# A change to a kernel

A Trainium2 kernel in raw Bass. Each change is traced through the code before it is run; then its result is given, and at the end why.

## The inputs

From the reference program:

~~~python
kernel_name = 'mk_conv_attn_hybrid_d4_conv_nchw512_r4_17d616'
~~~

The reference program's inputs, by name, type and shape:

~~~text
x: float32 [8, 128, 16, 16]
L0_conv_Wb: float32 [16, 128]
L0_conv_Wc: float32 [16, 128]
L0_conv_Wd: float32 [128, 128]
L0_conv_gamma: float32 [1]
L1_conv_W_qkv: float32 [384, 128]
L1_conv_b_qkv: float32 [384]
L1_conv_W_proj: float32 [128, 128]
L1_conv_b_proj: float32 [128]
L2_ffn_Wg: float32 [128, 8]
L2_ffn_W1: float32 [8, 128, 512]
L2_ffn_b1: float32 [8, 512]
L2_ffn_W2: float32 [8, 512, 128]
L2_ffn_b2: float32 [8, 128]
L3_attn_rope_cos: float32 [512, 16]
L3_attn_rope_sin: float32 [512, 16]
L3_attn_W_q: float32 [128, 128]
L3_attn_W_k: float32 [128, 128]
L3_attn_W_v: float32 [128, 128]
L3_attn_W_o: float32 [128, 128]
L3_attn_q_norm_w: float32 [16]
L3_attn_k_norm_w: float32 [16]
L3_ffn_router: float32 [128, 8]
L3_ffn_shared_gate: float32 [128, 64]
L3_ffn_shared_up: float32 [128, 64]
L3_ffn_shared_down: float32 [64, 128]
L3_ffn_W_gate: float32 [8, 128, 64]
L3_ffn_W_up: float32 [8, 128, 64]
L3_ffn_W_down: float32 [8, 64, 128]
~~~

## The kernel

This version passes the check below. Parts that the changes do not touch are left out, as marked.

~~~python
from contextlib import ExitStack
import concourse.bass as bass
from concourse import mybir
from concourse.alu_op_type import AluOpType as ALU
F32 = mybir.dt.float32
BF16 = mybir.dt.bfloat16
I32 = mybir.dt.int32
U32 = mybir.dt.uint32
ACT = mybir.ActivationFunctionType
AX = mybir.AxisListType
P = 128
IMAGES = 8
N = 256
TOKENS = IMAGES * N
GROUPS = 4
W = TOKENS // GROUPS
TILES = W // P
PAIR = W // N
NT = N // P
HEADS, HD = 8, 16
SLOTS = 4
TURNED = 2 * SLOTS
ROWS = HD + 1
EXPERTS = 8
FF = 512
FT = EXPERTS * FF // P
EH = 64
# ... lines 28 to 40 stand in the diff
    def turn(self, i, steps):
        self.base, self.count = i * steps, 0
    def __call__(self, ins):
        ins.then_inc(self.sem, 1)
        self.count += 1
        self.eng.wait_ge(self.sem, self.base + self.count)
        if self.idle is not None:
            self.eng.sem_inc(self.idle, 1)
    def ended(self, steps):
        assert self.count == steps, f"a turn has {self.count} linked steps, not {steps}"
def kernel_body(nc, A, out):
    with ExitStack() as ctx:
        def sb(name, shape, dt=F32):
# ... lines 54 to 64 stand in the diff
        XN_T = sb("XN_T", [P, TOKENS])
        R_C = sb("R_C", [P, TOKENS])
        ident = sb("ident", [P, P])
        ones = sb("ones", [P, P])
        identb = sb("identb", [P, P], BF16)
# ... lines 70 to 90 left out
        Wo3 = sb("Wo3", [P, P])
# ... lines 92 to 95 left out
        router = sb("router", [P, EXPERTS])
        Wgate = sb("Wgate", [P, EXPERTS, EH])
        Wup = sb("Wup", [P, EXPERTS, EH])
        Wdown = sb("Wdown", [P, 4, P])
        Sgate = sb("Sgate", [P, EH])
        Sup = sb("Sup", [P, EH])
        Sdown = sb("Sdown", [EH, P])
        rows_f = sb("rows_f", [3 * EXPERTS, EXPERTS, EH])
        iota_i = sb("iota_i", [P, EXPERTS], I32)
        iota8 = sb("iota8", [P, EXPERTS])
        expert_rows = sb("expert_rows", [3 * EXPERTS, EXPERTS * EH], BF16)
# ... lines 107 to 113 left out
        shift = sb("shift", [P, TILES])
# ... lines 115 to 119 left out
        mv = sb("mv", [P, TILES, 2])
# ... lines 121 to 125 left out
        var = sb("var", [P, 2 * TILES * 2 * HEADS])
        rstd = sb("rstd", [P, 2 * TILES * 2 * HEADS])
        ntmp = sb("ntmp", [P, 2 * TILES * 2 * HEADS])
        top2 = sb("top2", [P, TOKENS // P, 8])
        gate = sb("gate", [P, 5, TOKENS // P])
        y_s = sb("y_s", [P, W])
        xT_s = y_s
        idle = sem("idle")
        X = A["x"].rearrange("b c h w -> c b (h w)")
        OUT = out.rearrange("b c h w -> c b (h w)")
        def hold(eng):
            eng.sem_inc(idle, 1)
        def rsqrt(on, link, a, n, fused=True):
            y, v, t = rstd[:, a:a + n], var[:, a:a + n], ntmp[:, a:a + n]
            if fused:
                for k in range(RSQRT):
                    newton_step(on, link, k, y, v, t)
                return
            newton_step(on, link, 0, y, v, t)
            for _ in range(3):
                link(on.tensor_tensor(t, y, y, ALU.mult))
                link(on.tensor_tensor(t, t, v, ALU.mult))
                link(on.tensor_scalar(t, t, -0.5, 1.5, ALU.mult, ALU.add))
                link(on.tensor_tensor(y, t, y, ALU.mult))
# ... lines 150 to 167 left out
        s_wcT, s_wck, s_wp, s_wT, s_wk, s_b2 = (local(n) for n in (
            "conv_weights_turned", "conv_weights_kept", "bias_rows_placed", "weights_turned", "weights_kept", "b2_steps"))
# ... lines 170 to 172 left out
        s_ri, s_rg, s_r, s_rT, s_rTk = (local("l0_" + n) for n in ("rinv", "rinv_gamma", "r", "rT", "rT_kept"))
        s_st, s_mv, s_sq, s_gm, s_gmk = (local("l0_" + n) for n in ("stats", "moments", "squares", "group_moments", "group_moments_kept"))
        s_rs, s_xn, s_link, s_w3 = local("l0_rstd"), local("l0_xn"), local("l0_pool_steps"), local("rope_steps")
        p_m, a_m, d_m = local("l1_projected"), local("l1_q_stored"), local("l1_kv_stored")
        PARTS = 3
# ... lines 178 to 188 left out
        PREP = tuple((k, kind, half) for k in range(GROUPS) for kind, half in ((0, 0), (1, 0), (0, 1), (1, 1), (2, 0)))
        PREP_BANK = (B_L1,) * 8 + (0, 6, 2, 3) * 3
        PREP_TURN = tuple(L_PREP + 2 * (m // MADE) + (m % MADE) // 3 for m in range(len(PREP)))
        FIRST_PREPS = 11
# ... lines 193 to 581 left out
        UNITS = IMAGES * HEADS
        BURSTS = UNITS // 2
        HALVES = IMAGES * 2
        RING_S, RING_T = 3, 2
        AT_T, AT_MT, AT_PV = 3, 2, 5
        WARM = 4
        AT_OT, AT_ON, AT_Y, AT_XN, AT_XT = 8, 9, 11, 15, 17
        class LateGroups:
            PARTS = tuple(range(FIRST_PREPS, len(PREP)))
            AT = (0, 0, 1, 1, 3, 5, 6, 7, 8)
            BANK = (3, 4, 5, 3) + (5,) * 5
            DRIVE = {2: 2, 3: 1}
            LAST_GROUP = GROUPS - 1
            def __init__(self):
                self.s_made, self.s_kept, self.s_kept_v = sem("l1_late_made"), sem("l1_late_kept"), sem("l1_late_v_kept")
                self.s_steps, self.s_rs, self.s_xn = sem("l1_late_steps"), sem("l1_late_rstd"), sem("l1_late_xn")
# ... lines 598 to 603 left out
            def pe(self, pe, s):
                if s == AT_T:
                    for b in (RING_S, RING_S + 1):
                        self.wait_kept(pe, [i for i in range(len(self.PARTS)) if self.BANK[i] == b and self.AT[i] < AT_T][-1])
# ... lines 608 to 641 left out
            def dve(self, dve, s):
                for i, m in enumerate(self.PARTS):
                    k, kind, half = PREP[m]
                    if self.AT[i] == s and kind == 2:
                        dve.wait_ge(self.s_made, i + 1)
                        nc.vector.tensor_tensor(vall[:, k * TILES:(k + 1) * TILES, :, 0:HD],
                                                bank[self.BANK[i]][:, :].rearrange("p (t h d) -> p t h d", t=TILES, d=HD),
                                                bv_all[:, None, :].rearrange("p o (h d) -> p o h d", d=HD).broadcast_to([P, TILES, HEADS, HD]),
                                                ALU.add).then_inc(self.s_kept_v, 1)
            def pool(self, pool):
# ... lines 652 to 658 stand in the diff
            s_y, s_r, s_mv, s_rs, s_xn, s_xT, s_done = (sem(name + n) for n in ("_y", "_r", "_moments", "_rstd", "_xn", "_xnT", "_done"))
            s_link, s_link_p, s_zero6 = sem(name + "_steps"), sem(name + "_pool_steps"), sem(name + "_rows_zero")
            s_warm = sem(name + "_array_driven")
            width = 2 * (KEYS if windowed else N)
            def image_at(s, lag):
                n = (s - lag) // 4
                return n if (s - lag) % 4 == 0 and 0 <= n < IMAGES else None
# ... lines 666 to 672 stand in the diff
                def _(pe):
                    def operands(u):
                        image, half, j = u // HEADS, u % HEADS // SLOTS, u % SLOTS
                        at = slice(image * N, (image + 1) * N)
                        return half, 32 * j, at
                    def scores(u, t):
                        half, row, at = operands(u)
# ... lines 680 to 735 left out
                    def values(g):
# ... lines 737 to 742 left out
                        for kt in range(NT):
                            for j in range(SLOTS):
# ... lines 745 to 747 left out
                                if not windowed:
                                    ins = nc.tensor.matmul(to, v, E[:, kt * N:(kt + 1) * N], start=(kt == 0), stop=(kt == NT - 1),
                                                           skip_group_check=True)
                                elif kt == 0:
                                    ins = nc.tensor.matmul(to[:, 0:KEYS], v, E[:, 0:KEYS], start=True, stop=False, skip_group_check=True)
                                else:
                                    ins = nc.tensor.matmul(to[:, P:N], v, E[:, KEYS + WIN:2 * KEYS], start=False, stop=True,
                                                           skip_group_check=True)
                        ins.then_inc(s_PV, 1)
# ... lines 757 to 763 stand in the diff
                            for t in range(NT):
                                ins = nc.tensor.transpose(bank[7][:, t * P:(t + 1) * P],
                                                          XN_T[:, n * N + t * P:n * N + (t + 1) * P], ident[:, :])
                            ins.then_inc(s_xT, 1)
# ... lines 768 to 805 left out
                        if (n := image_at(s, AT_Y)) is not None:
                            pe.wait_ge(s_oTs, n + 1)
                            pe.wait_ge(s_sh, min(2 * n + 5, HALVES))
                            for t in range(NT):
# ... lines 810 to 815 stand in the diff
                        if late is not None and s >= 1:
                            late.act(act, s - 1)
                        if (n := image_at(s, AT_OT)) is not None:
                            act.wait_ge(s_PV, 2 * n + 2)
# ... lines 820 to 829 stand in the diff
                                ins = nc.scalar.activation(XN_T[:, a:a + P], R[:, a:a + P], ACT.Identity,
                                                           bias=shift[:, c:c + 1], scale=rstd[:, c:c + 1])
                            ins.then_inc(s_xn, 1)
                        for u in (2 * (s - AT_T), 2 * (s - AT_T) + 1):
                            if 0 <= u < UNITS:
                                act.wait_ge(s_T, u + 1)
                                if u >= TURNED:
                                    act.wait_ge(s_PV, (u - TURNED) // SLOTS + 1)
                                nc.scalar.activation(ET_all[:, u % TURNED, 0:width], bank[RING_S + u % RING_T][:, 0:width],
                                                     ACT.Exp).then_inc(s_E, 1)
                        if (n := image_at(s, AT_ON)) is not None:
                            act.wait_ge(s_oT, n + 1)
# ... lines 842 to 850 stand in the diff
                        if g >= 2:
                            dve.wait_ge(s_MT, g - 1)
                        nc.vector.tensor_reduce(shiftpad[:, g % 2, :, u % SLOTS, HD],
                                                bank[u % RING_S][:, 0:width].rearrange("p (t k) -> p t k", t=NT),
                                                AX.X, ALU.max, negate=True).then_inc(s_nm, 1)
                    for s in range(LAST):
# ... lines 857 to 879 left out
                        if (n := image_at(s, AT_Y)) is not None:
# ... lines 881 to 883 left out
                            nc.vector.tensor_tensor(R[:, at], bank[7][:, 0:N], R[:, at], ALU.add).then_inc(s_r, 1)
                            dve.wait_ge(s_r, n + 1)
                            if n >= PAIR:
                                dve.wait_ge(s_rs, n - 1)
                            for t in range(NT):
                                ins = nc.vector.bn_stats(stats[:, c + t, :], R[:, n * N + t * P:n * N + (t + 1) * P])
                            link(ins)
# ... lines 891 to 902 stand in the diff
                            pool.wait_ge(s_xn, n - 1)
                        link(nc.gpsimd.tensor_scalar(var[:, a:a + NT], mv[:, a:a + NT, 1], 1e-5, None, ALU.add))
                        rsqrt(nc.gpsimd, link, a, NT, fused=False)
                        link(nc.gpsimd.tensor_tensor(shift[:, a:a + NT], mv[:, a:a + NT, 0], rstd[:, a:a + NT], ALU.mult))
                        nc.gpsimd.tensor_scalar(shift[:, a:a + NT], shift[:, a:a + NT], -1.0, None, ALU.mult).then_inc(s_rs, 1)
        attention("l1", False, Wp1, Qp1, Kp1, LateGroups())
        layer1.close()
        QK3 = ctx.enter_context(nc.sbuf_tensor("QK3", [P, 4, TOKENS], F32))
        layer2 = ctx.enter_context(ExitStack())
        def sb2(name, shape, dt=F32):
            return layer2.enter_context(nc.sbuf_tensor(name, shape, dt))
# ... lines 914 to 917 left out
        ALL = TOKENS // P
        s_S, s_nm, s_E, s_ET, s_ETs, s_O = (sem("l2_" + n) for n in ("scores", "negmax", "exp", "ET", "ET_stored", "O"))
        s_r, s_st, s_mv, s_rs, s_xn, s_xT, s_done = (sem("l2_" + n) for n in (
            "r", "stats", "moments", "rstd", "xn", "xnT", "done"))
        s_lg, s_gap, s_e, s_p, s_pb, s_pbs = (sem("l2_" + n) for n in (
# ... lines 923 to 928 stand in the diff
            def _(pe):
# ... lines 930 to 935 stand in the diff
                            a = s * N + t * P
                            ins = nc.tensor.matmul(bank[s % 2][:, t * N:(t + 1) * N], XN_C[:, a:a + P], XN_C[:, s * N:(s + 1) * N],
                                                   start=True, stop=True)
                        ins.then_inc(s_S, 1)
                    if 0 <= (n := s - L_XT) < IMAGES:
                        pe.wait_ge(s_xn, n + 1)
# ... lines 942 to 957 left out
                    if 0 <= (n := s - L_ET) < IMAGES:
# ... lines 959 to 961 left out
                        for t in range(NT):
                            for kt in range(NT):
# ... lines 964 to 969 stand in the diff
                            ins = nc.tensor.matmul(bank[7][:, t * EXPERTS:(t + 1) * EXPERTS], XN_C[:, t * P:(t + 1) * P], Wg[:, :],
                                                   start=True, stop=True)
                        ins.then_inc(s_lg, 1)
# ... lines 973 to 981 left out
            def _(act):
                for s in range(TURNS):
                    if 0 <= (n := s - L_XN) < IMAGES:
                        act.wait_ge(s_rs, n // PAIR + 1)
                        if n >= PAIR:
                            act.wait_ge(s_xT, n - 1)
                        for t in range(n % PAIR * NT, (n % PAIR + 1) * NT):
                            a = n // PAIR * W + t * P
                            ins = nc.scalar.activation(xn_s[:, t * P:(t + 1) * P], R[:, a:a + P], ACT.Identity,
                                                       bias=shift[:, t:t + 1], scale=rstd[:, t:t + 1])
                        ins.then_inc(s_xn, 1)
                    if s < IMAGES:
                        act.wait_ge(s_nm, s + 1)
                        if s >= 2:
                            act.wait_ge(s_ET, s - 1)
                            act.wait_ge(s_ri, s - 1)
                        for t in range(NT):
# ... lines 999 to 1004 stand in the diff
                act.wait_ge(s_gap, 1)
                nc.scalar.activation(gate[:, 1, :], gate[:, 0, :], ACT.Exp).then_inc(s_e, 1)
                for k in range(4):
                    act.wait_ge(s_pb, k + 1)
                    nc.scalar.copy(PB[:, k // 2, k % 2 * W:(k % 2 + 1) * W], bank[k][:, :]).then_inc(s_pbs, 1)
            @block.vector
            def _(dve):
                link = Chain(dve, s_link)
                for s in range(TURNS):
                    if s < IMAGES:
# ... lines 1015 to 1017 left out
                        nc.vector.tensor_reduce(negmax[:, s % 2, 0, :], bank[s % 2][:, :].rearrange("p (t k) -> p t k", t=NT),
                                                AX.X, ALU.max, negate=True).then_inc(s_nm, 1)
                    if 0 <= (n := s - L_R) < IMAGES:
# ... lines 1021 to 1023 left out
                        for t in range(NT):
                            at = slice(n * N + t * P, n * N + (t + 1) * P)
# ... lines 1026 to 1031 stand in the diff
                        nc.vector.tensor_copy(ET_s[:, n % 2, :, :].rearrange("p k n -> p (k n)"), bank[2 + n % 2][:, :]).then_inc(s_ETs, 1)
                    if 0 <= (n := s - L_R) < IMAGES:
                        dve.wait_ge(s_r, n + 1)
                        if n % PAIR == 0 and n >= PAIR:
                            dve.wait_ge(s_rs, n // PAIR)
                        for t in range(NT):
                            ins = nc.vector.bn_stats(stats[:, c + t, :], R[:, n * N + t * P:n * N + (t + 1) * P])
                        ins.then_inc(s_st, 1)
                        dve.wait_ge(s_st, n + 1)
# ... lines 1041 to 1046 stand in the diff
                link(ins)
                nc.vector.tensor_tensor(gate[:, 0, :], top2[:, :, 1], top2[:, :, 0], ALU.subtract).then_inc(s_gap, 1)
                dve.wait_ge(s_e, 1)
                link(nc.vector.tensor_scalar(gate[:, 2, :], gate[:, 1, :], 1.0, None, ALU.add))
                link(nc.vector.reciprocal(gate[:, 3, :], gate[:, 2, :]))
                nc.vector.tensor_tensor(gate[:, 4, :], gate[:, 1, :], gate[:, 3, :], ALU.mult).then_inc(s_p, 1)
# ... lines 1053 to 1059 stand in the diff
                    link(nc.gpsimd.tensor_scalar(var[:, 0:TILES], mv[:, 0:TILES, 1], 1e-5, None, ALU.add))
                    rsqrt(nc.gpsimd, link, 0, TILES, fused=False)
                    link(nc.gpsimd.tensor_tensor(shift[:, 0:TILES], mv[:, 0:TILES, 0], rstd[:, 0:TILES], ALU.mult))
                    nc.gpsimd.tensor_scalar(shift[:, 0:TILES], shift[:, 0:TILES], -1.0, None, ALU.mult).then_inc(s_rs, 1)
# ... lines 1064 to 1067 left out
        s_sq, s_var, s_rot, s_cos, s_sum3, s_qp = (sem("l3_" + n) for n in (
            "squares", "mean_squares", "sines", "cosines", "rotated", "qk_ready"))
        s_qT, s_Ts, s_pad3 = sem("l3_qkT"), sem("l3_qkT_stored"), sem("l3_pads_set")
        s_link, s_link_p, s_mv2, s_rs2 = sem("ff_steps"), sem("ff_pool_steps"), sem("ff_moments"), sem("ff_rstd")
# ... lines 1072 to 1099 left out
        with nc.Block() as block:
# ... lines 1101 to 1281 left out
            def _(pool):
# ... lines 1283 to 1305 left out
                for s in range(LAST_FF):
# ... lines 1307 to 1315 left out
                    for part in range(2):
                        if (at := tile_at(s, SINES + part, 2)) is not None:
# ... lines 1318 to 1323 left out
                            if part == 0:
                                nc.gpsimd.tensor_tensor(y[:, :, :, 0:H], x[:, :, :, H:HD], sn[:, :, :, 0:H], ALU.mult)
# ... lines 1326 to 1467 stand in the diff
        "L3_attn_q_norm_w", "L3_attn_k_norm_w", "L3_ffn_router", "L3_ffn_shared_gate", "L3_ffn_shared_up",
        "L3_ffn_shared_down", "L3_ffn_W_gate", "L3_ffn_W_up", "L3_ffn_W_down"]
# ... lines 1470 to 1484 left out
~~~

## The check

Each version is built for the chip and then run in the instruction-level simulator with its race detector on. The run must end, and the outputs must be finite and agree with the reference within bounds. A version can fail by a data race, a semaphore race, a deadlock, NaN or inf, wrong values, a read of memory that it has not written, or a refusal by the build. The simulator fills memory that was never written with NaN and refuses most reads of bytes that still belong to an earlier tile.

## Change 1, to the kernel above

~~~diff
--- before.py
+++ after.py
@@ -28,13 +28,6 @@
 WIN = 32
 KEYS = WIN + P
 NO_KEY = -1.0e30
-class Signal:
-    def __init__(self, sem, per, ahead):
-        self.sem, self.per, self.ahead = sem, per, per if ahead else 0
-    def after(self, turn, count=None):
-        return turn * self.per + self.ahead + (self.per if count is None else count)
-    def before(self, turn):
-        return turn * self.per + self.ahead
 class Chain:
     def __init__(self, eng, sem, idle=None):
         self.eng, self.sem, self.idle, self.count, self.base = eng, sem, idle, 0, 0
@@ -54,11 +47,6 @@
             return ctx.enter_context(nc.sbuf_tensor(name, shape, dt))
         def sem(name):
             return ctx.enter_context(nc.semaphore(name))
-        def signal(name, per, ahead=False):
-            return Signal(nc.alloc_semaphore(name=name), per, ahead)
-        def over(signals):
-            nc.clear_and_free_semaphores([s.sem for s in signals])
-            nc.all_engine_barrier()
         bank = [ctx.enter_context(nc.psum_tensor(f"bank{k}", [P, 512], F32)) for k in range(8)]
         R = sb("R", [P, TOKENS])
         XN_C = sb("XN_C", [P, TOKENS])
@@ -652,7 +640,34 @@
                 k = self.LAST_GROUP
                 group_root(Chain(pool, self.s_steps), k)
                 nc.gpsimd.tensor_scalar(shift0[:, k, :], shift0[:, k, :], -1.0, None, ALU.mult).then_inc(self.s_rs, 1)
-        def attention(name, windowed, Wp, Qp, Kp, late=None):
+        class LastImage:
+            def __init__(self, name):
+                self.s_steps, self.s_rs, self.s_xn, self.s_xT, self.s_done = (sem(name + n) for n in (
+                    "_steps", "_rstd", "_xn", "_xnT", "_done"))
+                self.n, self.c = IMAGES - 1, (IMAGES - 1) % PAIR * NT
+            def dve(self, dve):
+                link, c = Chain(dve, self.s_steps), self.c
+                link(nc.vector.tensor_scalar(var[:, c:c + NT], mv[:, c:c + NT, 1], 1e-5, None, ALU.add))
+                rsqrt(nc.vector, link, c, NT)
+                nc.vector.scalar_tensor_tensor(shift[:, c:c + NT], mv[:, c:c + NT, 0], -1.0, rstd[:, c:c + NT],
+                                               ALU.mult, ALU.mult).then_inc(self.s_rs, 1)
+            def act_scale(self, act):
+                act.wait_ge(self.s_rs, 1)
+                for t in range(NT):
+                    a, c = self.n * N + t * P, self.c + t
+                    ins = nc.scalar.activation(XN_T[:, a:a + P], R[:, a:a + P], ACT.Identity,
+                                               bias=shift[:, c:c + 1], scale=rstd[:, c:c + 1])
+                ins.then_inc(self.s_xn, 1)
+            def pe(self, pe, to):
+                pe.wait_ge(self.s_xn, 1)
+                for t in range(NT):
+                    a = self.n * N + t * P
+                    ins = nc.tensor.transpose(to[:, t * P:(t + 1) * P], XN_T[:, a:a + P], ident[:, :])
+                ins.then_inc(self.s_xT, 1)
+            def act_keep(self, act, to):
+                act.wait_ge(self.s_xT, 1)
+                nc.scalar.copy(XN_C[:, self.n * N:(self.n + 1) * N], to[:, 0:N]).then_inc(self.s_done, 1)
+        def attention(name, windowed, Wp, Qp, Kp, late=None, weights=None):
             s_S, s_nm, s_T, s_E = (sem(name + n) for n in ("_scores", "_negmax", "_scoresT", "_exp"))
             s_MT, s_sh, s_PV = (sem(name + n) for n in ("_shift_turned", "_shift_added", "_PV"))
             s_o, s_OT, s_on, s_oT, s_oTs = (sem(name + n) for n in ("_o", "_oTurned", "_o_scaled", "_oBack", "_oBack_stored"))
@@ -666,7 +681,7 @@
             def half_at(s, lag):
                 g = (s - lag) // 2
                 return g if (s - lag) % 2 == 0 and 0 <= g < HALVES else None
-            LAST = 4 * (IMAGES - 1) + AT_XT + 1
+            LAST = 4 * (IMAGES - 2) + AT_XT + 1
             drive = {s: 2 for s in range(WARM)} if late is None else late.DRIVE
             with nc.Block() as block:
                 @block.tensor
@@ -757,7 +772,7 @@
                     for s in range(LAST):
                         if late is not None:
                             late.pe(pe, s)
-                        if (n := image_at(s, AT_XT)) is not None:
+                        if (n := image_at(s, AT_XT)) is not None and n < IMAGES - 1:
                             pe.wait_ge(s_xn, n + 1)
                             pe.wait_ge(s_sh, min(2 * n + 8, HALVES))
                             pe.wait_ge(s_r, min(n + 2, IMAGES))
@@ -810,6 +825,14 @@
                                 ins = nc.tensor.matmul(bank[7][:, t * P:(t + 1) * P], oT[:, t * P:(t + 1) * P], Wp[:, :],
                                                        start=True, stop=True)
                             ins.then_inc(s_y, 1)
+                        if weights is not None:
+                            if (n := image_at(s, AT_XT + 2)) is not None and n * NT < len(weights.tiles):
+                                pe.wait_ge(s_done, n + 1)
+                                weights.logits(pe, n * NT, range(n * NT, (n + 1) * NT), bank[RING_S + RING_T])
+                            if s in (LAST - 2, LAST - 1):
+                                if s == LAST - 2:
+                                    pe.wait_ge(weights.s_sh, 1)
+                                weights.turn(pe, s - LAST + 2, bank[RING_S + RING_T])
                 @block.scalar
                 def _(act):
                     for s in range(LAST):
@@ -820,10 +843,10 @@
                             if n >= 1:
                                 act.wait_ge(s_OT, n)
                             nc.scalar.copy(o_raw[:, :, :].rearrange("p f n -> p (f n)"), bank[6][:, :]).then_inc(s_o, 1)
-                        if (n := image_at(s, AT_XT)) is not None:
+                        if (n := image_at(s, AT_XT)) is not None and n < IMAGES - 1:
                             act.wait_ge(s_xT, n + 1)
                             nc.scalar.copy(XN_C[:, n * N:(n + 1) * N], bank[7][:, 0:N]).then_inc(s_done, 1)
-                        if (n := image_at(s, AT_XN)) is not None:
+                        if (n := image_at(s, AT_XN)) is not None and n < IMAGES - 1:
                             act.wait_ge(s_rs, n + 1)
                             for t in range(NT):
                                 a, c = n * N + t * P, n % PAIR * NT + t
@@ -842,9 +865,16 @@
                             if n >= 1:
                                 act.wait_ge(s_y, n)
                             nc.scalar.copy(oT[:, :], bank[7][:, 0:N]).then_inc(s_oTs, 1)
+                        if weights is not None:
+                            if s == BURSTS + 1:
+                                weights.exp(act)
+                            if s in (LAST - 2, LAST - 1):
+                                weights.keep(act, s - LAST + 2, bank[RING_S + RING_T])
                 @block.vector
                 def _(dve):
                     link = Chain(dve, s_link)
+                    if weights is not None:
+                        weight_link = Chain(dve, weights.s_steps)
                     def highest(u):
                         g = u // SLOTS
                         dve.wait_ge(s_S, u + 1)
@@ -891,12 +921,15 @@
                             for t in range(NT):
                                 ins = nc.vector.bn_aggr(mv[:, c + t, :], stats[:, c + t, :])
                             ins.then_inc(s_mv, 1)
+                        if weights is not None:
+                            for k in WEIGHT_STEPS.get(s - BURSTS, ()):
+                                weights.dve(dve, weight_link, k, bank[RING_S + RING_T])
                 @block.gpsimd
                 def _(pool):
                     if late is not None:
                         late.pool(pool)
                     link = Chain(pool, s_link_p)
-                    for n in range(IMAGES):
+                    for n in range(IMAGES - 1):
                         a = n % PAIR * NT
                         pool.wait_ge(s_mv, n + 1)
                         if n >= PAIR:
@@ -923,6 +956,7 @@
             "logits", "gap", "gap_exp", "gates", "gate_rows", "gate_rows_kept"))
         s_link, s_link_p, s_ri = sem("l2_steps"), sem("l2_pool_steps"), sem("l2_rinv")
         L_ET, L_O, L_R, L_XN, L_XT, L_LG = 1, 2, 2, 5, 6, 7
+        last1 = LastImage("l1_last")
         TURNS = IMAGES + L_LG
         with nc.Block() as block:
             @block.tensor
@@ -930,6 +964,8 @@
                 pe.wait_ge(w_l2, 14 * 16)
                 for s in range(TURNS):
                     if s < IMAGES:
+                        if s == IMAGES - 1:
+                            pe.wait_ge(last1.s_done, 1)
                         if s >= 2:
                             pe.wait_ge(s_E, s - 1)
                         for t in range(NT):
@@ -964,6 +1000,8 @@
                                 ins = nc.tensor.transpose(bank[2 + n % 2][:, kt * N + t * P:kt * N + (t + 1) * P],
                                                           E_s[:, n % 2, t, kt * P:(kt + 1) * P], ident[:, :])
                         ins.then_inc(s_ET, 1)
+                    if s == 3:
+                        last1.pe(pe, bank[6])
                     if 0 <= (n := s - L_LG) < IMAGES:
                         pe.wait_ge(s_done, n + 1)
                         for t in range(n * NT, (n + 1) * NT):
@@ -999,6 +1037,10 @@
                             ins = nc.scalar.activation(E_s[:, s % 2, t, :], bank[s % 2][:, t * N:(t + 1) * N], ACT.Exp,
                                                        bias=negmax[:, s % 2, 0, t:t + 1], accum_out=rowsum[:, s % 2, 0, t:t + 1])
                         ins.then_inc(s_E, 1)
+                    if s == 2:
+                        last1.act_scale(act)
+                    if s == 3:
+                        last1.act_keep(act, bank[6])
                     if 0 <= (n := s - L_XT) < IMAGES:
                         act.wait_ge(s_xT, n + 1)
                         nc.scalar.copy(XN_C[:, n * N:(n + 1) * N], bank[6][:, 0:N]).then_inc(s_done, 1)
@@ -1026,6 +1068,8 @@
                             ins = nc.vector.scalar_tensor_tensor(R[:, at], bank[4 + n % 2][:, t * P:(t + 1) * P],
                                                                  rinv[:, n % 2, 0, t:t + 1], R[:, at], ALU.mult, ALU.add)
                         ins.then_inc(s_r, 1)
+                    if s == 1:
+                        last1.dve(dve)
                     if 0 <= (n := s - L_ET) < IMAGES:
                         dve.wait_ge(s_ET, n + 1)
                         nc.vector.reciprocal(rinv[:, n % 2, 0, 0:NT], rowsum[:, n % 2, 0, :]).then_inc(s_ri, 1)
@@ -1041,6 +1085,13 @@
                         for t in range(NT):
                             ins = nc.vector.bn_aggr(mv[:, c + t, :], stats[:, c + t, :])
                         ins.then_inc(s_mv, 1)
+                        if n == IMAGES - 1:
+                            dve.wait_ge(s_mv, n + 1)
+                            dve.wait_ge(s_xn, n - 1)
+                            link(nc.vector.tensor_scalar(var[:, 0:TILES], mv[:, 0:TILES, 1], 1e-5, None, ALU.add))
+                            rsqrt(nc.vector, link, 0, TILES)
+                            nc.vector.scalar_tensor_tensor(shift[:, 0:TILES], mv[:, 0:TILES, 0], -1.0, rstd[:, 0:TILES],
+                                                           ALU.mult, ALU.mult).then_inc(s_rs, 1)
                 dve.wait_ge(s_lg, IMAGES)
                 for t in range(ALL):
                     ins = nc.vector.max(top2[:, t, :], bank[7][:, t * EXPERTS:(t + 1) * EXPERTS])
@@ -1053,7 +1104,8 @@
             @block.gpsimd
             def _(pool):
                 link = Chain(pool, s_link_p)
-                for k in range(IMAGES // PAIR):
+                pool.wait_ge(last1.s_xn, 1)
+                for k in range(IMAGES // PAIR - 1):
                     pool.wait_ge(s_mv, (k + 1) * PAIR)
                     if k >= 1:
                         pool.wait_ge(s_xn, k * PAIR)
@@ -1326,142 +1378,212 @@
                             else:
                                 nc.gpsimd.tensor_tensor(y[:, :, :, H:HD], x[:, :, :, 0:H], sn[:, :, :, H:HD], ALU.mult).then_inc(s_rot, 1)
         layer2.close()
-        attention("l3", True, Wo3, QK3[:, 0:2, :], QK3[:, 2:4, :])
         pr = sb("pr", [P, 4, ALL, EXPERTS])
         best = sb("best", [P, 3, ALL])
         top2i = sb("top2i", [P, ALL, 8], U32)
         top2f = sb("top2f", [P, ALL, 8])
         w_parts = sb("w_parts", [P, ALL, PARTS, EXPERTS], BF16)
         wT = sb("wT", [PARTS * EXPERTS, TOKENS], BF16)
-        s_lg, s_sh, s_pe, s_wp, s_wT, s_rT, s_rc = (sem("l3_" + n) for n in (
-            "logits", "shifted", "router_exp", "weight_parts", "weightsT", "residualT", "residual_c"))
-        s_link = sem("router_steps")
+        class ExpertWeights:
+            def __init__(self, name, tiles):
+                self.s_lg, self.s_sh, self.s_pe, self.s_wp, self.s_wT, self.s_kept, self.s_steps = (sem(name + n) for n in (
+                    "_logits", "_shifted", "_exp", "_parts", "_turned", "_kept", "_steps"))
+                self.tiles, self.last = tiles, tiles[-1]
+            def logits(self, pe, first, tiles, to):
+                for i, t in enumerate(tiles):
+                    ins = nc.tensor.matmul(to[:, (first + i) * EXPERTS:(first + i + 1) * EXPERTS], XN_C[:, t * P:(t + 1) * P],
+                                           router[:, :], start=True, stop=True)
+                if tiles[-1] == self.last:
+                    ins.then_inc(self.s_lg, 1)
+            def exp(self, act):
+                at = slice(self.tiles[0], self.last + 1)
+                act.wait_ge(self.s_sh, 1)
+                nc.scalar.activation(pr[:, 1, at, :], pr[:, 0, at, :], ACT.Exp).then_inc(self.s_pe, 1)
+            def dve(self, dve, link, k, to):
+                count = len(self.tiles)
+                wide = [P, count, EXPERTS]
+                at = slice(self.tiles[0], self.last + 1)
+                p0, p1, p2, p3 = (pr[:, n, at, :] for n in range(4))
+                parts = [w_parts[:, at, part, :] for part in range(PARTS)]
+                scores = to[:, 0:count * EXPERTS].rearrange("p (t e) -> p t e", e=EXPERTS)
+                if k == 0:
+                    dve.wait_ge(self.s_lg, 1)
+                    link(nc.vector.tensor_reduce(best[:, 0, at], scores, AX.X, ALU.max))
+                elif k == 1:
+                    nc.vector.tensor_tensor(p0, scores, best[:, 0, at, None].broadcast_to(wide), ALU.subtract).then_inc(self.s_sh, 1)
+                elif k == 2:
+                    dve.wait_ge(self.s_pe, 1)
+                    link(nc.vector.tensor_reduce(best[:, 1, at], p1, AX.X, ALU.add))
+                elif k == 3:
+                    link(nc.vector.reciprocal(best[:, 2, at], best[:, 1, at]))
+                elif k == 4:
+                    link(nc.vector.tensor_tensor(p2, p1, best[:, 2, at, None].broadcast_to(wide), ALU.mult))
+                elif k == 5:
+                    for t in self.tiles:
+                        ins = nc.vector.max(top2[:, t, :], pr[:, 2, t, :])
+                    link(ins)
+                elif k == 6:
+                    for t in self.tiles:
+                        ins = nc.vector.max_index(top2i[:, t, :], top2[:, t, :], pr[:, 2, t, :])
+                    link(ins)
+                elif k == 7:
+                    link(nc.vector.tensor_copy(top2f[:, at, :], top2i[:, at, :]))
+                elif k in (8, 9):
+                    link(nc.vector.tensor_tensor((p0, p3)[k - 8], iota8[:, None, :].broadcast_to(wide),
+                                                 top2f[:, at, k - 8:k - 7].broadcast_to(wide), ALU.is_equal))
+                elif k == 10:
+                    link(nc.vector.tensor_tensor(p0, p0, p3, ALU.add))
+                elif k == 11:
+                    link(nc.vector.tensor_tensor(p3, p0, p2, ALU.mult))
+                elif k in (12, 14):
+                    link(nc.vector.tensor_copy(parts[(k - 12) // 2], p3))
+                elif k in (13, 15):
+                    link(nc.vector.tensor_tensor(p3, p3, parts[(k - 13) // 2], ALU.subtract))
+                else:
+                    nc.vector.tensor_copy(parts[PARTS - 1], p3).then_inc(self.s_wp, 1)
+            def turn(self, pe, i, to):
+                if i == 0:
+                    pe.wait_ge(self.s_wp, 1)
+                else:
+                    pe.wait_ge(self.s_kept, i)
+                for j in range(TILES):
+                    ins = nc.tensor.matmul(to[0:PARTS * EXPERTS, j * P:(j + 1) * P], w_parts[:, self.tiles[0] + i * TILES + j, :, :],
+                                           identb[:, :], start=True, stop=True)
+                ins.then_inc(self.s_wT, 1)
+            def keep(self, act, i, to):
+                a = (self.tiles[0] + i * TILES) * P
+                act.wait_ge(self.s_wT, i + 1)
+                nc.scalar.copy(wT[:, a:a + W], to[0:PARTS * EXPERTS, :]).then_inc(self.s_kept, 1)
+        WEIGHT_STEPS = {0: (0, 1), 2: (2, 3, 4), 3: (5,), 4: (6, 7), 5: (8, 9, 10, 11), 6: (12, 13, 14, 15, 16)}
+        late_weights = ExpertWeights("l3_w_late", range(ALL // 2, ALL))
+        attention("l3", True, Wo3, QK3[:, 0:2, :], QK3[:, 2:4, :], None, ExpertWeights("l3_w_early", range(ALL // 2)))
+        BLOCKS = 5
+        STEPS = GROUPS * BLOCKS
+        D_LAG4, C_RING = 2, 4
+        B_OTHER = 7
+        s_G, s_Up, s_si, s_m, s_rw, s_c, s_Dn = (sem("ex_" + n) for n in (
+            "gate", "up", "silu", "product", "weights", "weighted", "down"))
+        s_sum, s_out = sem("ex_sum"), sem("out_stored")
+        LATE_STEPS = {3: (0, 1), 4: (2, 3, 4), 5: (5, 6, 7), 6: (8, 9, 10, 11), 7: (12, 13, 14, 15, 16)}
+        last3 = LastImage("l3_last")
+        a_s = sb("a_s", [P, C_RING, W])
+        c_s = sb("c_s", [P, C_RING, W])
+        out_s = sb("out_s", [P, 2, W])
+        def ex_rows(q):
+            return P if q % BLOCKS < 4 else EH
+        def weighted_up_to(q):
+            return q // BLOCKS * 4 + min(q % BLOCKS, 4)
         with nc.Block() as block:
             @block.tensor
             def _(pe):
-                for t in range(ALL):
-                    ins = nc.tensor.matmul(bank[4][:, t * EXPERTS:(t + 1) * EXPERTS], XN_C[:, t * P:(t + 1) * P],
-                                           router[:, :], start=True, stop=True)
-                ins.then_inc(s_lg, 1)
-                for t in range(ALL):
-                    nc.tensor.transpose(bank[t // TILES][:, t % TILES * P:(t % TILES + 1) * P], R[:, t * P:(t + 1) * P],
-                                        ident[:, :]).then_inc(s_rT, 1)
-                pe.wait_ge(s_rc, GROUPS)
-                pe.wait_ge(s_wp, 1)
-                for t in range(ALL):
-                    nc.tensor.matmul(bank[t // TILES][0:PARTS * EXPERTS, t % TILES * P:(t % TILES + 1) * P],
-                                     w_parts[:, t, :, :], identb[:, :], start=True, stop=True).then_inc(s_wT, 1)
+                for q in range(STEPS + D_LAG4):
+                    if q < STEPS:
+                        g, b = divmod(q, BLOCKS)
+                        m = ex_rows(q)
+                        if q >= 2:
+                            pe.wait_ge(s_si, q - 1)
+                        nc.tensor.matmul(bank[q % 2][0:m, :], Wgate[:, 2 * b:2 * b + 2, :] if b < 4 else Sgate[:, :],
+                                         XN_C[:, g * W:(g + 1) * W], start=True, stop=True).then_inc(s_G, 1)
+                        if q >= 2:
+                            pe.wait_ge(s_m, q - 1)
+                        nc.tensor.matmul(bank[2 + q % 2][0:m, :], Wup[:, 2 * b:2 * b + 2, :] if b < 4 else Sup[:, :],
+                                         XN_C[:, g * W:(g + 1) * W], start=True, stop=True).then_inc(s_Up, 1)
+                        if b < 4:
+                            r = g * 4 + b
+                            if r >= 2:
+                                pe.wait_ge(s_c, r - 1)
+                            if g >= 2:
+                                pe.wait_ge(late_weights.s_kept, g - 1)
+                            nc.tensor.matmul(bank[4 + r % 2][:, :], expert_rows[:, b * P:(b + 1) * P],
+                                             wT[:, g * W:(g + 1) * W], start=True, stop=True).then_inc(s_rw, 1)
+                    if (d := q - D_LAG4) >= 0:
+                        g, b = divmod(d, BLOCKS)
+                        to = bank[6 + g % 2]
+                        if b == 0:
+                            if g == 1:
+                                pe.wait_ge(late_weights.s_sh, 1)
+                            if g == 2:
+                                pe.wait_ge(late_weights.s_kept, 2)
+                            if g >= 2:
+                                pe.wait_ge(s_sum, g - 1)
+                            for t in range(TILES):
+                                a = g * W + t * P
+                                nc.tensor.matmul(to[:, t * P:(t + 1) * P], R[:, a:a + P], ident[:, :],
+                                                 start=True, stop=False, skip_group_check=True)
+                        m = ex_rows(d)
+                        if b < 4:
+                            pe.wait_ge(s_c, weighted_up_to(d) + 1)
+                        else:
+                            pe.wait_ge(s_m, d + 1)
+                        nc.tensor.matmul(to[:, :], Wdown[:, b, :] if b < 4 else Sdown[:, :], c_s[0:m, d % C_RING, :],
+                                         start=False, stop=(b == BLOCKS - 1), skip_group_check=True).then_inc(s_Dn, 1)
+                    if q == 1:
+                        last3.pe(pe, bank[B_OTHER])
+                    if q == 2:
+                        pe.wait_ge(last3.s_done, 1)
+                        late_weights.logits(pe, 0, late_weights.tiles, bank[B_OTHER])
+                    if q in (8, 9):
+                        pe.wait_ge(s_sum, 1)
+                        late_weights.turn(pe, q - 8, bank[6])
             @block.scalar
             def _(act):
-                act.wait_ge(s_sh, 1)
-                nc.scalar.activation(pr[:, 1, :, :], pr[:, 0, :, :], ACT.Exp).then_inc(s_pe, 1)
-                for g in range(GROUPS):
-                    act.wait_ge(s_rT, (g + 1) * TILES)
-                    nc.scalar.copy(R_C[:, g * W:(g + 1) * W], bank[g][:, :]).then_inc(s_rc, 1)
-                for g in range(GROUPS):
-                    act.wait_ge(s_wT, (g + 1) * TILES)
-                    nc.scalar.copy(wT[:, g * W:(g + 1) * W], bank[g][0:PARTS * EXPERTS, :])
+                for q in range(STEPS):
+                    m = ex_rows(q)
+                    act.wait_ge(s_G, q + 1)
+                    if q >= C_RING:
+                        act.wait_ge(s_m, q - C_RING + 1)
+                    nc.scalar.activation(a_s[0:m, q % C_RING, :], bank[q % 2][0:m, :], ACT.Silu).then_inc(s_si, 1)
+                    if q == 0:
+                        last3.act_scale(act)
+                    if q == 1:
+                        last3.act_keep(act, bank[B_OTHER])
+                    if q == 3:
+                        late_weights.exp(act)
+                    if q in (8, 9):
+                        late_weights.keep(act, q - 8, bank[6])
+                act.wait_ge(s_Dn, STEPS)
+                g = GROUPS - 1
+                act.wait_ge(s_out, 16 * (GROUPS - 2))
+                nc.scalar.copy(out_s[0:64, g % 2, :], bank[6 + g % 2][0:64, :]).then_inc(s_sum, 1)
             @block.vector
             def _(dve):
-                link = Chain(dve, s_link)
-                wide = [P, ALL, EXPERTS]
-                dve.wait_ge(s_lg, 1)
-                logits = bank[4][:, 0:ALL * EXPERTS].rearrange("p (t e) -> p t e", e=EXPERTS)
-                link(nc.vector.tensor_reduce(best[:, 0, :], logits, AX.X, ALU.max))
-                nc.vector.tensor_tensor(pr[:, 0, :, :], logits, best[:, 0, :, None].broadcast_to(wide), ALU.subtract).then_inc(s_sh, 1)
-                dve.wait_ge(s_pe, 1)
-                link(nc.vector.tensor_reduce(best[:, 1, :], pr[:, 1, :, :], AX.X, ALU.add))
-                link(nc.vector.reciprocal(best[:, 2, :], best[:, 1, :]))
-                link(nc.vector.tensor_tensor(pr[:, 2, :, :], pr[:, 1, :, :], best[:, 2, :, None].broadcast_to(wide), ALU.mult))
-                for t in range(ALL):
-                    ins = nc.vector.max(top2[:, t, :], pr[:, 2, t, :])
-                link(ins)
-                for t in range(ALL):
-                    ins = nc.vector.max_index(top2i[:, t, :], top2[:, t, :], pr[:, 2, t, :])
-                link(ins)
-                link(nc.vector.tensor_copy(top2f[:, :, :], top2i[:, :, :]))
-                for n in range(2):
-                    link(nc.vector.tensor_tensor(pr[:, 3 * n, :, :], iota8[:, None, :].broadcast_to(wide),
-                                                 top2f[:, :, n:n + 1].broadcast_to(wide), ALU.is_equal))
-                link(nc.vector.tensor_tensor(pr[:, 0, :, :], pr[:, 0, :, :], pr[:, 3, :, :], ALU.add))
-                link(nc.vector.tensor_tensor(pr[:, 3, :, :], pr[:, 0, :, :], pr[:, 2, :, :], ALU.mult))
-                for part in range(PARTS - 1):
-                    link(nc.vector.tensor_copy(w_parts[:, :, part, :], pr[:, 3, :, :]))
-                    link(nc.vector.tensor_tensor(pr[:, 3, :, :], pr[:, 3, :, :], w_parts[:, :, part, :], ALU.subtract))
-                nc.vector.tensor_copy(w_parts[:, :, PARTS - 1, :], pr[:, 3, :, :]).then_inc(s_wp, 1)
-        a_s = sb("a_s", [P, 2, W])
-        c_s = sb("c_s", [P, 2, W])
-        BLOCKS = 5
-        s_G, s_Up, s_si = (signal(n, BLOCKS) for n in ("ex_gate", "ex_up", "ex_silu"))
-        s_m, s_c, s_Dn = (signal(n, BLOCKS, True) for n in ("ex_product", "ex_weighted", "ex_down"))
-        def two_before(n):
-            return n - 1 if n >= 2 else -n
-        s_rw = signal("ex_weights", BLOCKS - 1)
-        s_out, s_sum = signal("out_stored", 16, True), signal("ex_sum", 1, True)
-        with nc.Block() as block:
-            @block.tensor
-            def _(pe):
-                pe.sem_inc(s_Dn.sem, s_Dn.ahead)
-                with pe.Fori(0, GROUPS) as i:
-                    for s in range(BLOCKS + 1):
-                        if s < BLOCKS:
-                            m = P if s < 4 else EH
-                            pe.wait_ge(s_m.sem, s_m.after(i, two_before(s)))
-                            if s == 4:
-                                hold(pe)
-                            for to, w, done in ((bank[s % 2], Wgate[:, 2 * s:2 * s + 2, :] if s < 4 else Sgate[:, :], s_G),
-                                                (bank[2 + s % 2], Wup[:, 2 * s:2 * s + 2, :] if s < 4 else Sup[:, :], s_Up)):
-                                nc.tensor.matmul(to[0:m, :], w, XN_C[:, bass.ds(i * W, W)], start=True, stop=True).then_inc(done.sem, 1)
-                            if s < 4:
-                                pe.wait_ge(s_c.sem, s_c.after(i, s - 1 if s >= 2 else s - 2))
-                                hold(pe)
-                                nc.tensor.matmul(bank[4 + s % 2][:, :], expert_rows[:, s * P:(s + 1) * P],
-                                                 wT[:, bass.ds(i * W, W)], start=True, stop=True).then_inc(s_rw.sem, 1)
-                        n = s - 1
-                        if n >= 0:
-                            if n == 0:
-                                pe.wait_ge(s_sum.sem, s_sum.before(i))
-                            pe.wait_ge(s_c.sem, s_c.after(i, n + 1))
-                            m = P if n < 4 else EH
-                            nc.tensor.matmul(bank[6][:, :], Wdown[:, n, :] if n < 4 else Sdown[:, :], c_s[0:m, n % 2, :],
-                                             start=(n == 0), stop=(n == BLOCKS - 1)).then_inc(s_Dn.sem, 1)
-            @block.scalar
-            def _(act):
-                with act.Fori(0, GROUPS) as i:
-                    for n in range(BLOCKS):
-                        m = P if n < 4 else EH
-                        act.wait_ge(s_G.sem, s_G.after(i, n + 1))
-                        act.wait_ge(s_m.sem, s_m.after(i, two_before(n)))
-                        nc.scalar.activation(a_s[0:m, n % 2, :], bank[n % 2][0:m, :], ACT.Silu).then_inc(s_si.sem, 1)
-            @block.vector
-            def _(dve):
-                for ahead in (s_sum, s_m, s_c):
-                    dve.sem_inc(ahead.sem, ahead.ahead)
-                with dve.Fori(0, GROUPS) as i:
-                    for n in range(BLOCKS):
-                        m = P if n < 4 else EH
-                        dve.wait_ge(s_Up.sem, s_Up.after(i, n + 1))
-                        dve.wait_ge(s_si.sem, s_si.after(i, n + 1))
-                        dve.wait_ge(s_Dn.sem, s_Dn.after(i, two_before(n)))
-                        nc.vector.tensor_tensor(c_s[0:m, n % 2, :], a_s[0:m, n % 2, :], bank[2 + n % 2][0:m, :],
-                                                ALU.mult).then_inc(s_m.sem, 1)
-                        dve.wait_ge(s_m.sem, s_m.after(i, n + 1))
-                        if n < 4:
-                            dve.wait_ge(s_rw.sem, s_rw.after(i, n + 1))
-                            nc.vector.tensor_tensor(c_s[:, n % 2, :], c_s[:, n % 2, :], bank[4 + n % 2][:, :],
-                                                    ALU.mult).then_inc(s_c.sem, 1)
-                        else:
-                            dve.sem_inc(s_c.sem, 1)
-                    dve.wait_ge(s_Dn.sem, s_Dn.after(i))
-                    dve.wait_ge(s_out.sem, s_out.before(i))
-                    nc.vector.tensor_tensor(y_s[:, :], bank[6][:, :], R_C[:, bass.ds(i * W, W)], ALU.add).then_inc(s_sum.sem, 1)
+                last3.dve(dve)
+                link = Chain(dve, late_weights.s_steps)
+                def weigh(q):
+                    r = weighted_up_to(q)
+                    dve.wait_ge(s_m, q + 1)
+                    dve.wait_ge(s_rw, r + 1)
+                    nc.vector.tensor_tensor(c_s[:, q % C_RING, :], c_s[:, q % C_RING, :], bank[4 + r % 2][:, :],
+                                            ALU.mult).then_inc(s_c, 1)
+                for q in range(STEPS + 1):
+                    if q < STEPS:
+                        m = ex_rows(q)
+                        dve.wait_ge(s_Up, q + 1)
+                        dve.wait_ge(s_si, q + 1)
+                        if q >= C_RING:
+                            dve.wait_ge(s_Dn, q - C_RING + 1)
+                        nc.vector.tensor_tensor(c_s[0:m, q % C_RING, :], a_s[0:m, q % C_RING, :], bank[2 + q % 2][0:m, :],
+                                                ALU.mult).then_inc(s_m, 1)
+                        if q % BLOCKS < 4:
+                            weigh(q)
+                    g = (q - D_LAG4 - 1) // BLOCKS
+                    if (q - D_LAG4 - 1) % BLOCKS == BLOCKS - 1 and 0 <= g < GROUPS - 1:
+                        dve.wait_ge(s_Dn, (g + 1) * BLOCKS)
+                        if g >= 2:
+                            dve.wait_ge(s_out, 16 * (g - 1))
+                        nc.vector.tensor_copy(out_s[:, g % 2, :], bank[6 + g % 2][:, :]).then_inc(s_sum, 1)
+                    for k in LATE_STEPS.get(q, ()):
+                        late_weights.dve(dve, link, k, bank[B_OTHER])
+                dve.wait_ge(s_Dn, STEPS)
+                dve.wait_ge(s_out, 16 * (GROUPS - 2))
+                g = GROUPS - 1
+                nc.vector.tensor_copy(out_s[64:P, g % 2, :], bank[6 + g % 2][64:P, :]).then_inc(s_sum, 1)
             @block.sync
             def _(sp):
-                sp.sem_inc(s_out.sem, s_out.ahead)
-                with sp.Fori(0, GROUPS) as i:
-                    sp.wait_ge(s_sum.sem, s_sum.after(i))
-                    sp.dma_start(OUT[:, bass.ds(i * PAIR, PAIR), :], y_s[:, :].rearrange("p (b n) -> p b n", n=N)).then_inc(s_out.sem, 16)
-                sp.wait_ge(s_out.sem, 16 * (GROUPS + 1))
+                for g in range(GROUPS):
+                    sp.wait_ge(s_sum, g + 1 if g < GROUPS - 1 else GROUPS + 1)
+                    sp.dma_start(OUT[:, g * PAIR:(g + 1) * PAIR, :], out_s[:, g % 2, :].rearrange("p (b n) -> p b n", n=N)).then_inc(s_out, 16)
+                sp.wait_ge(s_out, 16 * GROUPS)
 _INS = ["x", "L0_conv_Wb", "L0_conv_Wc", "L0_conv_Wd", "L0_conv_gamma", "L1_conv_W_qkv", "L1_conv_b_qkv",
         "L1_conv_W_proj", "L1_conv_b_proj", "L2_ffn_Wg", "L2_ffn_W1", "L2_ffn_b1", "L2_ffn_W2", "L2_ffn_b2",
         "L3_attn_rope_cos", "L3_attn_rope_sin", "L3_attn_W_q", "L3_attn_W_k", "L3_attn_W_v", "L3_attn_W_o",
~~~

### Trace

1. The hunks in order.
   - `Signal`, `signal` and `over` are removed.
   - `LastImage` is new: five semaphores, and `var/rstd/shift[:, 2:4]` for image 7 (c = 7 % 2 * 2 = 2).
   - `attention` gains `weights`. `LAST` goes from 46 to 42, and the image-7 scale, turn-back and keep leave the block. Bank 5 serves the router weights. Pool makes 7 trips.
   - Layer 2 runs `last1` through bank 6. Its last norm group moves from Pool to DVE.
   - `ExpertWeights` replaces the router block, for tiles 0–7 (early) and 8–15 (late).
   - The expert block is unrolled to 20 steps: `a_s` and `c_s` become rings of 4, `out_s` has two slots, the residual enters through PE, and stores share `s_out`.

2. Does any remaining name depend on `Signal`? Its users `s_G`, `s_m`, `s_out` and the rest are rebuilt with `sem`. `ALL` and `PARTS` are set before use, and `WEIGHT_STEPS` is set before the l3 call. The names resolve in the printed lines.

3. Attention with LAST = 42. Image 7 reaches AT_Y at s = 28 + 11 = 39, so its R and `mv` are still made. DVE's `dve.wait_ge(s_rs, n - 1)` asks for 6 at n = 7, and Pool gives 7. Image 6 is scaled at s = 39 and turned at s = 41. That turn's `s_r` wait of min(8, 8) is met by DVE at s = 39. No printed wait asks for the missing eighth count.

4. Early weights, bank 5. The printed attention lines use banks 0–2 for scores, 3–4 for turned scores, and 6 and 7. Some PE lines are left out, so every use of bank 5 cannot be listed. Logits run at s = 19, 23, 27, 31 after `s_done` reaches 1, 2, 3, 4, and the last matmul raises `s_lg`.
   DVE takes steps 0–1 at s = 32, ACT `exp` comes at s = 33, and the DVE steps end at s = 38 with `s_wp`. PE turns at s = 40 and 41, with ACT keeping each. `pe.wait_ge(self.s_kept, i)` protects bank 5 between the two turns. ACT at 40 needs only PE's turn at 40, and PE at 41 needs ACT at 40, so there is no cycle.

5. DVE read-after-write inside `dve(...)`. The Trainium skill, on the Vector engine, says that its drain does not make same-engine read-after-write safe. Steps 0, 2–15 go through `link`, which waits. Step 2 waits for `s_pe`, so step 8 rewriting `p0` follows ACT's read of it. The early and late instances have separate semaphores and tile ranges. Closed.

6. `last1` in layer 2. DVE at s = 1 reads `mv[:, 2:4]`, while layer 2's first `bn_aggr` there is n = 1 at s = 3, behind DVE's own waits for `s_r` and `s_st`. ACT scales at s = 2, PE turns into bank 6 at s = 3, and ACT keeps at s = 3. The next printed use of bank 6 is the XT turn at s = 6, behind ACT's `s_xn` from s = 5, which ACT's FIFO places after the keep. Scores of image 7 wait for `last1.s_done`. Pool begins with `pool.wait_ge(last1.s_xn, 1)`, so `shift` is not overwritten early.

7. Last layer-2 group on DVE. At n = 7 (s = 9) it waits for `s_mv` 8 and `s_xn` 6. The sixth scale is ACT at s = 10 and needs `s_rs` 3, which is Pool's group 2 on `s_mv` 6. None of these needs DVE to pass s = 9. `s_xn` 6 implies that Pool's third increment happened, so DVE's `s_rs` increment is certainly the fourth. `scalar_tensor_tensor` takes SBUF operands. Closed.

8. Expert start. `last3.dve` leads, ACT scales at q = 0, PE turns into bank 7 at q = 1, and ACT keeps. At q = 2 PE waits for `last3.s_done`, then writes the late logits to bank 7. DVE reads them at q = 3. Group 1's accumulation in bank 7 starts at q = 7 (d = 5) after `late_weights.s_sh` 1.
   The late turns use bank 6 at q = 8 and 9 after `s_sum` 1. DVE gives that at q = 7, since (7−3) % 5 = 4, on `s_Dn` 5 from PE at q = 6. Group 2 reclaims bank 6 at q = 12 after `s_kept` 2. Is there a cycle? Late step 16 runs on DVE at q = 7 and needs no PE work from q = 8.

9. Rings. Banks 0/1 wait for `s_si` q − 1, banks 2/3 for `s_m` q − 1, banks 4/5 for `s_c` r − 1. `a_s` at q = 4 waits for `s_m` 1. `c_s` at q = 4 waits for `s_Dn` 1, and at q = 19 for 16. `weighted_up_to(7)` = 6 and weigh asks for `s_rw` 7, which matches r = 6 at q = 7. The residual matmul `R.T @ ident` gives channel-by-token, and Wdown continues with `start=False` and no second open group in that bank.

10. `s_sum` has two raising engines at the end. Could ACT's increment meet SP's wait for 3? ACT waits for `s_Dn` 20, which needs DVE's product 19, queued after the group-2 copy at q = 17. So count 3 is always DVE's, and the final wait for 5 needs both halves. ACT reads partitions 0–63 and DVE 64–127 of bank 7: different quadrants, which the Trainium skill's PSUM page reports as clean.

11. `s_out`. SP issues `sp.dma_start(OUT[...], out_s[:, g % 2, ...]).then_inc(s_out, 16)` for g = 0 after `s_sum` 1 and for g = 1 after `s_sum` 2, with no wait on `s_out` between. DVE makes those at q = 7 and q = 12. Its next reuse is at q = 17, g = 2, slot 0: `dve.wait_ge(s_out, 16 * (g - 1))`, which is 16.
    At that point stores 0 and 1 may both be in flight. The wait means store 0, but increments of store 1 count toward it too. The Trainium skill's DMA page says completion is not FIFO per issuing engine, and that a semaphore shared by two DMAs in flight can reach 16·(k+1) before DMA k has landed.

12. Does another line force store 0 to end before store 1 starts? Group 1's copy skips the wait because of `if g >= 2`. SP waits only for `s_sum`, and no PE wait names `s_out`. None does. In the old code, DVE waited for the preceding store before each sum, so one store was in flight; that wait is gone.

13. The same at the tail. DVE and ACT wait for 32 (`16 * (GROUPS - 2)`) before writing slot 1, while store 2, issued after `s_sum` 3, may be in flight beside store 1. Store 2's increments can help meet a wait meant for store 1. SP's last wait for 64 is the full total and is sound.

14. Weighing. Buffers, banks and step counts close in the printed lines. The SBUF total cannot be formed. The standing fault is `s_out` at 16, then at 32: a wait that increments of two unordered stores can meet. It exists structurally on every schedule, although the stores are five steps apart and timing alone would probably give right values. The overwrite of `out_s` is its consequence, so a semaphore race is the forecast; the remaining doubt is whether same-queue stores count as ordered in the check.

Verdict before the run: it fails with a semaphore race (chance of passing: 41 in 100).

### Result

The version failed with a semaphore race.

~~~text
SemaphoreRace: DVE (I-8298) waits for semaphore $236 out_stored >= 16, which can be met by SP (I-8316) (incremented it to 16) and also by SP (I-8318) (incremented it to 32): on hardware the wait may pass after either.
~~~

## Trying a fix

Trace step 11 found it: I-8298 is DVE's wait for 16 at q = 17, and I-8316 and I-8318 are SP's unordered stores 0 and 1 on `out_stored`. Step 13's waits for 32 share it, so SP should wait for each store before issuing the next.

~~~diff
--- before.py
+++ after.py
@@ -1583,4 +1583,6 @@
                 for g in range(GROUPS):
                     sp.wait_ge(s_sum, g + 1 if g < GROUPS - 1 else GROUPS + 1)
+                    if g >= 1:
+                        sp.wait_ge(s_out, 16 * g)
                     sp.dma_start(OUT[:, g * PAIR:(g + 1) * PAIR, :], out_s[:, g % 2, :].rearrange("p (b n) -> p b n", n=N)).then_inc(s_out, 16)
                 sp.wait_ge(s_out, 16 * GROUPS)
~~~

SP now issues store g only after `s_out` 16 * g. Store 1's increments follow those counted by DVE's wait for 16, and store 2's follow those counted by both tail waits for 32. Store 3 follows `s_sum` 5. SP waits only for stores it has already issued, so no cycle arises, and no semaphore or buffer is added. The remaining risk is another fault, such as `s_sum` raised by two engines or a left-out line. Chance of passing: 85 in 100.

The patched version gave wrong values.

~~~text
output 0 (8, 128, 16, 16): relative error 5.663e-01 (under 2e-2 is asked for); farthest at (6, 15, 5, 4): -0.7469373941421509 for 12.280021667480469
~~~

### A second try, on top of the first

The `out_stored` race is gone. Wrong values, which it hid, now show. For each group PE writes four residual matmuls into `to`, one 2 KiB bank, each with `start=True`. The Trainium skill's PSUM page says that such a start clears the written-bits of the whole bank, not only of its columns. After t = 3 only columns 384 to 511 have bits set, so the first `Wdown` matmul with `start=False` overwrites columns 0 to 383 and the residual there is lost. The farthest point fits: image 6, pixel (5, 4), is token 5 * 16 + 4 = 84 of group 3, in tile 0. Trace step 9 missed these four starts. Only t = 0 may clear; later tiles then find clear bits and overwrite their own columns. Other printed runs of starts, `logits` and `turn`, accumulate nothing afterwards.

~~~diff
--- before.py
+++ after.py
@@ -1510,5 +1510,5 @@
                                 a = g * W + t * P
                                 nc.tensor.matmul(to[:, t * P:(t + 1) * P], R[:, a:a + P], ident[:, :],
-                                                 start=True, stop=False, skip_group_check=True)
+                                                 start=(t == 0), stop=False, skip_group_check=True)
                         m = ex_rows(d)
                         if b < 4:
~~~

The start at t = 0 clears the bits left by group 0, the late logits or the late turns. Tiles 1 to 3 overwrite stale data and set their bits, so all 512 columns hold the residual when the five down matmuls add to it. The columns are disjoint and every quadrant is written. No wait or buffer changes. A further wrong value from a left-out use of bank 5 remains possible. Chance of passing: 91 in 100.

The patched version passed the check.

The run confirms both edits: with the race mended values were wrong, and the `start` edit alone mended them. It tells nothing of a chip, where the patched version was not run. The patch cures both faults. SP's wait gives up overlap between stores, though both slots stay. "Other printed runs of starts" passes over `values`, which does continue with `start=False`; its destination `to` is set in left-out lines. No other printed place needs mending.

## Why change 1 failed

The rule of the race comes from the message and from the Trainium skill's DMA page: completion is not FIFO per issuing engine, so a count short of the full total of two stores in flight that both raise it proves neither. Before the change DVE waited for the preceding store before every sum, so one store was in flight.

The second rule is the PSUM page's: a start clears the written-bits of the whole bank in the quadrants that it writes, so where several tiles there are all written first and only then do later matmuls add to them, only the first of those tiles may start with a clear. Before the change nothing was accumulated onto the residual in PSUM: PE turned it there, ACT kept it in `R_C`, and DVE added `R_C` to the finished sum.

By the DMA page a chip could be harmed: partial increments of both stores can sum to 16 while store 0 still reads `out_s`. Five steps separate the stores, so harm is a matter of timing; not run.

The trace in hindsight. Step 11 decided it; steps 12 and 13 support it. The result settles the doubt in step 14: the check does not count the increments of two stores on one semaphore as ordered because the stores share a queue.

Step 9 is false where it says "no second open group in that bank": the four residual tiles are such groups. Step 14 therefore errs in "Buffers, banks and step counts close" and in "timing alone would probably give right values". The run with the race mended gave wrong values, and the patched version, which differs from it only in `start=(t == 0)`, passed.

Step 4 rests partly on left-out lines, and says so.

To carry over. When output stores become double-buffered, check that each slot's reuse wait cannot be met by another store in flight: give each slot its own semaphore, or let the later store be issued only after the earlier one has landed. When a residual enters PSUM by several matmuls into the same quadrants of one bank and later matmuls add to it, check that none after the first has `start=True`.
